# A change to a kernel

A Trainium2 kernel in Tile for eight cores. Each change is traced through the code before it is run; then its result is given, and at the end why.

## The inputs

From the reference program:

~~~python
kernel_name = 'mk_adj_resnorm_d2_adj_r2_90cfc2'
~~~

The reference program's inputs, by name, type and shape, before any split over the cores:

~~~text
x: bfloat16 [4096, 128]
adj: bfloat16 [4096, 4096]
L0_gnn_x2: bfloat16 [4096, 128]
L0_gnn_eps1: bfloat16 [1]
L0_gnn_eps2: bfloat16 [1]
L0_gnn_W1: bfloat16 [3, 128, 128]
L0_gnn_b1: bfloat16 [3, 128]
L0_gnn_W2: bfloat16 [3, 128, 128]
L0_gnn_b2: bfloat16 [3, 128]
L0_gnn_Wm: bfloat16 [128, 256]
L0_gnn_bm: bfloat16 [128]
L1_gnn_gcn_w: bfloat16 [128, 128]
L1_gnn_gcn_b: bfloat16 [128]
L1_gnn_ln_g: bfloat16 [128]
L1_gnn_ln_b: bfloat16 [128]
L1_gnn_w_in: bfloat16 [128, 512]
L1_gnn_conv_w: bfloat16 [256, 4]
L1_gnn_conv_b: bfloat16 [256]
L1_gnn_w_xp: bfloat16 [256, 40]
L1_gnn_w_dt: bfloat16 [8, 256]
L1_gnn_b_dt: bfloat16 [256]
L1_gnn_A_log: bfloat16 [256, 16]
L1_gnn_D_skip: bfloat16 [256]
L1_gnn_w_out: bfloat16 [256, 128]
~~~

## The kernel

This version passes the check below. Lines that stand in the diff are not repeated here, as marked.

~~~python
import concourse.bass as bass
from concourse import mybir
from concourse.masks import make_identity
BF = mybir.dt.bfloat16
F32 = mybir.dt.float32
AF = mybir.ActivationFunctionType
ALU = mybir.AluOpType
# ... lines 8 to 15 stand in the diff
def kernel(tc, ins, outs):
    nc = tc.nc
# ... lines 18 to 24 stand in the diff
        tc.tile_pool(name="wk", bufs=2) as wk,
        tc.tile_pool(name="ps", bufs=1, space=bass.MemoryType.PSUM) as ps,
    ):
        def mm(o, l, r, st=True, sp=True):
# ... lines 29 to 99 stand in the diff
        cen_m = cst.tile([128, 128], BF, name="cen_m")
        nc.vector.tensor_tensor(cen_m[:], ident[:], mean_m[:], ALU.subtract)
        eighth = cst.tile([128, 128], BF, name="eighth")
        nc.vector.memset(eighth[:], 0.125)
        epsc = cst.tile([128, 1], F32, name="epsc")
        nc.vector.memset(epsc[:], EPS)
        hmask = cst.tile([128, 8], F32, name="hmask")
        nc.vector.memset(hmask[:], 1.0)
# ... lines 108 to 223 stand in the diff
                    else:
                        nc.vector.tensor_scalar(h[:], pl[:], 0.0, None, ALU.max)
                    hs[t] = h
            pl = ps.tile([128, 128], F32, name="pl", tag="c", bufs=2)
# ... lines 228 to 259 stand in the diff
            mm(pc[:], cen_m[:], hr[:])
            sq = wk.tile([128, W], BF, name="sq")
# ... lines 262 to 415 stand in the diff
~~~

## The check

Each version is built for the chip and then run in the instruction-level simulator with its race detector on. The run must end, and the outputs must be finite and agree with the reference within bounds. A version can fail by a data race, a semaphore race, a deadlock, NaN or inf, wrong values, a read of memory that it has not written, or a refusal by the build. The simulator fills memory that was never written with NaN and refuses most reads of bytes that still belong to an earlier tile. Tile gives a tile its slot at its first write; tiles of one tag take their slots in the order in which the code first writes them, while other ready work may be reordered; a deadlock over slots is found when the kernel is built. The race detector takes semaphore waits and drains, with what follows from them, as order. Queue order serves between TensorE's matmuls and transposes, except in the row-tile case below; on another engine it does not order a compute instruction's write after an earlier compute instruction's read, whatever the distance. It also counts as data races, when nothing orders them, two engines on one PSUM bank and 32-partition quadrant, reads included; two matmuls from different row tiles of one tiling mode into one bank and quadrant; and two Pool instructions in which different Q7 cores both read or both write the same 16 partitions, the cores being counted from each operand's start partition. A wait on an engine's compute instruction covers its earlier compute instructions. Most reads of SBUF or PSUM bytes last written under another tensor's name are refused, padding included.

## Change 1, to the kernel above

~~~diff
--- before.py
+++ after.py
@@ -8,8 +8,9 @@
 GROUP = [list(range(8))]
 N = 4096
 KB = 32
-NS = 4
-W = 131
+NS = 2
+W = 259
+OD, EV = 2, 131
 EPS = 1e-5
 def input_shard_spec():
     return {}
@@ -18,7 +19,7 @@
     out = outs[0]
     pid_s = nc.sync.partition_id()
     pid_v = nc.vector.partition_id()
-    pid_a = nc.scalar.partition_id()
+    pid_g = nc.gpsimd.partition_id()
     with (
         tc.tile_pool(name="cst", bufs=1) as cst,
         tc.tile_pool(name="big", bufs=1) as big,
@@ -29,71 +30,73 @@
             nc.tensor.matmul(o, l, r, start=st, stop=sp)
         nc.scalar.preload_act_table_set("natural_log_exp_and_others")
         adj = ins["adj"]
-        adj_n = [big.tile([128, N], BF, name="adjn", bufs=3) for j in range(NS)]
-        def load_adj(j, pieces):
+        adj_v = adj[:, :].rearrange("(b p two) k -> b two p k", p=128, two=2)
+        adj_n = [big.tile([128, N], BF, name="adjn", bufs=3) for _ in range(2 * NS)]
+        def load_adj(i, pieces):
             w = N // pieces
-            for i in range(pieces):
+            for c in range(pieces):
                 nc.sync.dma_start(
-                    out=adj_n[j][:, i * w:(i + 1) * w],
-                    in_=adj[bass.ds(pid_s * 128 + j * 1024, 128), i * w:(i + 1) * w],
+                    out=adj_n[i][:, c * w:(c + 1) * w],
+                    in_=adj_v[bass.ds(pid_s + (i // 2) * 8, 1), i % 2, :, c * w:(c + 1) * w].rearrange("u p k -> (u p) k"),
                 )
-        xk = big.tile([128, KB, 128], BF, name="xk")
-        x2k = big.tile([128, KB, 128], BF, name="x2k")
-        halo = big.tile([12, N], BF, name="halo")
-        load_adj(0, 2)
-        nc.sync.dma_start(out=xk[:], in_=ins["x"][:, :].rearrange("(kb p) f -> p kb f", p=128))
+        xk = big.tile([128, 16, 2, 128], BF, name="xk")
+        x2k = big.tile([128, 16, 2, 128], BF, name="x2k")
+        halo = big.tile([6, N], BF, name="halo")
+        xr = cst.tile([128, NS, 2, 128], BF, name="xr")
+        x_v = ins["x"][:, :].rearrange("(b p two) f -> p b two f", p=128, two=2)
+        load_adj(0, 4)
+        nc.sync.dma_start(out=xk[:], in_=x_v)
+        nc.sync.dma_start(out=x2k[:], in_=ins["L0_gnn_x2"][:, :].rearrange("(b p two) f -> p b two f", p=128, two=2))
         load_adj(1, 1)
-        nc.sync.dma_start(out=x2k[:], in_=ins["L0_gnn_x2"][:, :].rearrange("(kb p) f -> p kb f", p=128))
         load_adj(2, 1)
         load_adj(3, 1)
-        wrap = nc.sync.snap((pid_s * 128 + (N - 3)) % N)
+        wrap = nc.sync.snap((pid_s * 256 + (N - 3)) % N)
         nc.sync.dma_start(out=halo[0:3, :], in_=adj[bass.ds(wrap, 3), :])
-        for j in range(1, NS):
-            nc.sync.dma_start(out=halo[3 * j:3 * j + 3, :], in_=adj[bass.ds(pid_s * 128 + (j * 1024 - 3), 3), :])
-        xr = cst.tile([128, NS, 128], BF, name="xr")
-        for j in range(NS):
-            nc.sync.dma_start(out=xr[:, j, :], in_=ins["x"][bass.ds(pid_s * 128 + j * 1024, 128), :])
+        nc.sync.dma_start(out=halo[3:6, :], in_=adj[bass.ds(pid_s * 256 + 2045, 3), :])
+        ident = cst.tile([128, 128], BF, name="ident")
+        make_identity(nc, ident[:])
+        gd = nc.gpsimd.dma_start
         w_nat = cst.tile([128, 8, 128], BF, name="w_nat")
         for t, name in enumerate(("L0_gnn_W1", "L0_gnn_W2")):
-            nc.scalar.dma_start(out=w_nat[:, 3 * t:3 * t + 3, :], in_=ins[name][:, :, :].rearrange("l o f -> o l f"))
-        nc.scalar.dma_start(out=w_nat[:, 6:8, :], in_=ins["L0_gnn_Wm"][:, :].rearrange("o (t f) -> o t f", t=2))
+            gd(out=w_nat[:, 3 * t:3 * t + 3, :], in_=ins[name][:, :, :].rearrange("l o f -> o l f"))
+        gd(out=w_nat[:, 6:8, :], in_=ins["L0_gnn_Wm"][:, :].rearrange("o (t f) -> o t f", t=2))
         OFF_B1, OFF_B2, OFF_BM, OFF_GB, OFF_CB, OFF_DT = 0, 384, 768, 896, 1024, 1280
         brow = cst.tile([128, 1536], BF, name="brow")
         nc.vector.memset(brow[:], 0.0)
         for o, n, name in ((OFF_B1, 384, "L0_gnn_b1"), (OFF_B2, 384, "L0_gnn_b2")):
-            nc.scalar.dma_start(out=brow[0:1, o:o + n], in_=ins[name][:, :].rearrange("(u l) o -> u (l o)", u=1))
-        for o, n, name in ((OFF_BM, 128, "L0_gnn_bm"), (OFF_GB, 128, "L1_gnn_gcn_b"), (OFF_CB, 256, "L1_gnn_conv_b"), (OFF_DT, 256, "L1_gnn_b_dt")):
-            nc.scalar.dma_start(out=brow[0:1, o:o + n], in_=ins[name][:].rearrange("(u o) -> u o", u=1))
+            gd(out=brow[0:1, o:o + n], in_=ins[name][:, :].rearrange("(u l) o -> u (l o)", u=1))
         eps_b = cst.tile([128, 2], BF, name="eps_b")
         for t, name in enumerate(("L0_gnn_eps1", "L0_gnn_eps2")):
-            nc.scalar.dma_start(out=eps_b[:, t:t + 1], in_=ins[name][:].rearrange("(u o) -> u o", u=1).to_broadcast([128, 1]))
+            gd(out=eps_b[:, t:t + 1], in_=ins[name][:].rearrange("(u o) -> u o", u=1).to_broadcast([128, 1]))
+        for j in range(NS):
+            nc.sync.dma_start(
+                out=xr[:, j, :, :],
+                in_=ins["x"][:, :].rearrange("(b p two) f -> b p two f", p=128, two=2)[bass.ds(pid_s + j * 8, 1)].rearrange("u p two f -> (u p) two f"),
+            )
+        for o, n, name in ((OFF_BM, 128, "L0_gnn_bm"), (OFF_GB, 128, "L1_gnn_gcn_b"), (OFF_CB, 256, "L1_gnn_conv_b"), (OFF_DT, 256, "L1_gnn_b_dt")):
+            gd(out=brow[0:1, o:o + n], in_=ins[name][:].rearrange("(u o) -> u o", u=1))
         gcn_w = cst.tile([128, 128], BF, name="gcn_w")
-        nc.scalar.dma_start(out=gcn_w[:], in_=ins["L1_gnn_gcn_w"][:, :])
+        gd(out=gcn_w[:], in_=ins["L1_gnn_gcn_w"][:, :])
         lng_b = cst.tile([128, 2], BF, name="lng_b")
         for t, name in enumerate(("L1_gnn_ln_g", "L1_gnn_ln_b")):
-            nc.scalar.dma_start(out=lng_b[:, t:t + 1], in_=ins[name][:].rearrange("(p o) -> p o", o=1))
+            gd(out=lng_b[:, t:t + 1], in_=ins[name][:].rearrange("(p o) -> p o", o=1))
         w_in = cst.tile([128, 512], BF, name="w_in")
-        nc.scalar.dma_start(out=w_in[:], in_=ins["L1_gnn_w_in"][:, :])
+        gd(out=w_in[:], in_=ins["L1_gnn_w_in"][:, :])
         cw_b = cst.tile([128, 2, 4], BF, name="cw_b")
-        nc.scalar.dma_start(out=cw_b[:], in_=ins["L1_gnn_conv_w"][:, :].rearrange("(a p) k -> p a k", p=128))
+        gd(out=cw_b[:], in_=ins["L1_gnn_conv_w"][:, :].rearrange("(a p) k -> p a k", p=128))
         w_xp = cst.tile([128, 2, 40], BF, name="w_xp")
-        nc.scalar.dma_start(out=w_xp[:], in_=ins["L1_gnn_w_xp"][:, :].rearrange("(a p) k -> p a k", p=128))
+        gd(out=w_xp[:], in_=ins["L1_gnn_w_xp"][:, :].rearrange("(a p) k -> p a k", p=128))
         w_dt = cst.tile([8, 256], BF, name="w_dt")
-        nc.scalar.dma_start(out=w_dt[:], in_=ins["L1_gnn_w_dt"][:, :])
+        gd(out=w_dt[:], in_=ins["L1_gnn_w_dt"][:, :])
         dsk_b = cst.tile([128, 2], BF, name="dsk_b")
-        nc.scalar.dma_start(out=dsk_b[:], in_=ins["L1_gnn_D_skip"][:].rearrange("(a p) -> p a", p=128))
+        gd(out=dsk_b[:], in_=ins["L1_gnn_D_skip"][:].rearrange("(a p) -> p a", p=128))
         w_out = cst.tile([128, 2, 128], BF, name="w_out")
-        nc.scalar.dma_start(out=w_out[:], in_=ins["L1_gnn_w_out"][:, :].rearrange("(a p) o -> p a o", p=128))
+        gd(out=w_out[:], in_=ins["L1_gnn_w_out"][:, :].rearrange("(a p) o -> p a o", p=128))
         alog_b = cst.tile([128, 4], BF, name="alog_b")
-        alog_v = ins["L1_gnn_A_log"][:, :].rearrange("(a c h d) n -> c (d n) (a) h", a=2, c=8, h=2)
+        alog_v = ins["L1_gnn_A_log"][:, :].rearrange("(a c h d) n -> c (d n) a h", a=2, c=8, h=2)
         for a in range(2):
-            nc.scalar.dma_start(
-                out=alog_b[:, 2 * a:2 * a + 2],
-                in_=alog_v[bass.ds(pid_a, 1), :, a, :].rearrange("u p h -> (u p) h"),
-            )
-        ident = cst.tile([128, 128], BF, name="ident")
-        make_identity(nc, ident[:])
-        ones = cst.tile([128, 128], BF, name="ones")
+            gd(out=alog_b[:, 2 * a:2 * a + 2], in_=alog_v[bass.ds(pid_g, 1), :, a, :].rearrange("u p h -> (u p) h"))
+        ones = cst.tile([128, W], BF, name="ones")
         nc.vector.memset(ones[:], 1.0)
         mean_m = cst.tile([128, 128], BF, name="mean_m")
         nc.vector.memset(mean_m[:], 1.0 / 128)
@@ -108,116 +111,137 @@
         nc.vector.memset(hmask[:, 0:1], 0.0)
         hm = cst.tile([128, 1], F32, name="hm")
         nc.vector.tensor_copy(hm[:], hmask[:, bass.ds(pid_v, 1)])
+        states = [cst.tile([128, 2 + NS * 1024], BF, name=f"state{q}") for q in range(4)]
+        for q in range(4):
+            nc.vector.memset(states[q][:, 0:2], 0.0)
+        cas = [cst.tile([128, 514], BF, name=f"cas{i}") for i in range(4)]
+        for c in cas:
+            nc.vector.memset(c[:, 0:1], 0.0)
+            nc.vector.memset(c[:, 513:514], 0.0)
+        xs_dt = [cst.tile([128, 8, 128], BF, name=f"xsdt{j}") for j in range(NS)]
+        for t in xs_dt:
+            nc.vector.memset(t[64:128].rearrange("p r m -> p (r m)"), 0.0)
+        xs_du = [cst.tile([32, 8, 256], BF, name=f"xsdu{j}") for j in range(NS)]
+        bcs = [cst.tile([128, 4, 8, 128], BF, name=f"bcs{j}") for j in range(NS)]
+        w_t = cst.tile([128, 8, 128], BF, name="w_t")
         twoeps = cst.tile([128, 2], F32, name="twoeps")
-        nc.vector.tensor_scalar(twoeps[:], eps_b[:], 2.0, None, ALU.add)
-        lng = cst.tile([128, 2], F32, name="lng")
-        nc.vector.tensor_copy(lng[:], lng_b[:])
-        dsk = cst.tile([128, 2], F32, name="dsk")
-        nc.vector.tensor_copy(dsk[:], dsk_b[:])
-        cw = cst.tile([128, 2, 4], F32, name="cw")
-        nc.vector.tensor_copy(cw[:], cw_b[:])
-        a_sc = cst.tile([128, 4], F32, name="a_sc")
-        nc.scalar.activation(a_sc[:], alog_b[:], AF.Exp)
-        nc.vector.tensor_scalar(a_sc[:], a_sc[:], -1.0, None, ALU.mult)
+        xb = cst.tile([128, NS, 2, 128], F32, name="xb")
+        def setup_l0():
+            nc.vector.tensor_scalar(twoeps[:], eps_b[:], 2.0, None, ALU.add)
+            pt = ps.tile([128, 8, 128], BF, name="pt", tag="c", bufs=2)
+            for i in range(8):
+                nc.tensor.transpose(pt[:, i, :], w_nat[:, i, :], ident[:])
+            nc.scalar.copy(w_t[:], pt[:])
+        def setup_res():
+            bm_ps = ps.tile([128, 128], F32, name="bm_ps", tag="c", bufs=2)
+            mm(bm_ps[:], ones[:, 0:128], brow[:, OFF_BM:OFF_BM + 128])
+            for j in range(NS):
+                nc.vector.tensor_tensor(xb[:, j], xr[:, j], bm_ps[:].unsqueeze(1).to_broadcast([128, 2, 128]), ALU.add)
         e0 = cst.tile([128, 4, 128], BF, name="e0")
         e1 = cst.tile([128, 4, 128], BF, name="e1")
         es = cst.tile([128, 4, 128], BF, name="es")
-        for t, e in ((0, e0), (1, e1)):
-            nc.gpsimd.tensor_copy(
-                e[:].rearrange("p q (d n) -> p (q d) n", n=16),
-                ident[:, 32 * t:32 * t + 32].unsqueeze(2).to_broadcast([128, 32, 16]),
-            )
-        nc.gpsimd.tensor_add(es[:], e0[:], e1[:])
         rsel = cst.tile([128, 2, 4, 128], BF, name="rsel")
-        for t, e in ((0, e0), (1, e1)):
-            pt = ps.tile([128, 4, 128], BF, name="pt", tag="t", bufs=2)
-            for q in range(4):
-                nc.tensor.transpose(pt[:, q, :], e[:, q, :], ident[:])
-            nc.vector.tensor_copy(rsel[:, t, :, :], pt[:])
-        w_t = cst.tile([128, 8, 128], BF, name="w_t")
-        pt = ps.tile([128, 8, 128], BF, name="pt", tag="t", bufs=2)
-        for i in range(8):
-            nc.tensor.transpose(pt[:, i, :], w_nat[:, i, :], ident[:])
-        nc.vector.tensor_copy(w_t[:], pt[:])
+        a_sc = cst.tile([128, 4], F32, name="a_sc")
+        lng = cst.tile([128, 2], F32, name="lng")
+        dsk = cst.tile([128, 2], F32, name="dsk")
+        cw = cst.tile([128, 2, 4], F32, name="cw")
         diag = cst.tile([128, 4, 2, 128], BF, name="diag")
         w_k = cst.tile([128, 4, 2, 128], BF, name="w_k")
-        for k in range(4):
+        xdt_t = cst.tile([8, 2, 128], BF, name="xdt_t")
+        w_c = cst.tile([128, 2, 256], BF, name="w_c")
+        w_bc = cst.tile([128, 2, 2, 128], BF, name="w_bc")
+        def setup_l1():
+            nc.vector.tensor_copy(lng[:], lng_b[:])
+            nc.vector.tensor_copy(dsk[:], dsk_b[:])
+            nc.vector.tensor_copy(cw[:], cw_b[:])
+            for k in range(4):
+                for a in range(2):
+                    nc.vector.tensor_scalar(diag[:, k, a, :], ident[:], cw[:, a, k:k + 1], None, ALU.mult)
+            for k in range(4):
+                pk = ps.tile([128, 2, 128], F32, name="pk", tag="c", bufs=2)
+                for a in range(2):
+                    mm(pk[:, a, :], ones[:, 0:128], diag[:, k, a, :])
+                nc.vector.tensor_tensor(w_k[:, k, :, :], pk[:], w_in[:, 0:256].rearrange("p (a c) -> p a c", a=2), ALU.mult)
+            pt = ps.tile([8, 2, 128], BF, name="pt8", tag="c", bufs=2)
             for a in range(2):
-                nc.vector.tensor_scalar(diag[:, k, a, :], ident[:], cw[:, a, k:k + 1], None, ALU.mult)
-        for k in range(4):
-            pk = ps.tile([128, 2, 128], F32, name="pk", tag="c", bufs=2)
+                nc.tensor.transpose(pt[:, a, :], w_xp[:, a, 0:8], ident[:])
+            nc.vector.tensor_copy(xdt_t[:], pt[:])
+            pk = ps.tile([128, 2, 256], F32, name="pk2", tag="c", bufs=2)
             for a in range(2):
-                mm(pk[:, a, :], ones[:], diag[:, k, a, :])
-            nc.vector.tensor_tensor(w_k[:, k, :, :], pk[:], w_in[:, 0:256].rearrange("p (a c) -> p a c", a=2), ALU.mult)
-        pt = ps.tile([8, 2, 128], BF, name="pt8", tag="t", bufs=2)
-        for a in range(2):
-            nc.tensor.transpose(pt[:, a, :], w_xp[:, a, 0:8], ident[:])
-        xdt_t = cst.tile([8, 2, 128], BF, name="xdt_t")
-        nc.vector.tensor_copy(xdt_t[:], pt[:])
-        w_c = cst.tile([128, 2, 256], BF, name="w_c")
-        pk = ps.tile([128, 2, 256], F32, name="pk2", tag="c", bufs=2)
-        for a in range(2):
-            mm(pk[:, a, :], xdt_t[:, a, :], w_dt[:])
-        nc.vector.tensor_copy(w_c[:], pk[:])
-        w_bc = cst.tile([128, 2, 2, 128], BF, name="w_bc")
-        for t in range(2):
-            for a in range(2):
+                mm(pk[:, a, :], xdt_t[:, a, :], w_dt[:])
+            nc.vector.tensor_copy(w_c[:], pk[:])
+            for t in range(2):
+                for a in range(2):
+                    nc.gpsimd.tensor_copy(
+                        w_bc[:, a, t, :].rearrange("p (d n) -> p d n", n=16),
+                        w_xp[:, a, 8 + 16 * t:24 + 16 * t].unsqueeze(1).to_broadcast([128, 8, 16]),
+                    )
+        def setup_scan():
+            nc.scalar.activation(a_sc[:], alog_b[:], AF.Exp)
+            nc.vector.tensor_scalar(a_sc[:], a_sc[:], -1.0, None, ALU.mult)
+            for t, e in ((0, e0), (1, e1)):
                 nc.gpsimd.tensor_copy(
-                    w_bc[:, a, t, :].rearrange("p (d n) -> p d n", n=16),
-                    w_xp[:, a, 8 + 16 * t:24 + 16 * t].unsqueeze(1).to_broadcast([128, 8, 16]),
+                    e[:].rearrange("p (a h) (d n) -> p a (h d) n", a=2, n=16),
+                    ident[:, 0:64].rearrange("p (a e c) -> p e a c", a=2, e=2)[:, t].unsqueeze(3).to_broadcast([128, 2, 16, 16]),
                 )
-        bm_ps = ps.tile([128, 128], F32, name="bm_ps", tag="c", bufs=2)
-        mm(bm_ps[:], ones[:], brow[:, OFF_BM:OFF_BM + 128])
-        xb = cst.tile([128, NS, 128], F32, name="xb")
-        nc.vector.tensor_tensor(xb[:], xr[:], bm_ps[:].unsqueeze(1).to_broadcast([128, NS, 128]), ALU.add)
+            nc.gpsimd.tensor_add(es[:], e0[:], e1[:])
+            for t, e in ((0, e0), (1, e1)):
+                pt = ps.tile([128, 4, 128], BF, name="pt", tag="c", bufs=2)
+                for q in range(4):
+                    nc.tensor.transpose(pt[:, q, :], e[:, q, :], ident[:])
+                nc.vector.tensor_copy(rsel[:, t, :, :], pt[:])
         adj_t = big.tile([128, KB, NS * W], BF, name="adj_t")
-        x_new = cst.tile([128, NS, 128], BF, name="x_new")
-        x_all = big.tile([128, KB, 128], BF, name="x_all")
-        g0 = ps.tile([128, W], F32, name="g0", tag="g0")
-        g1 = ps.tile([128, 3 * W], F32, name="g1", tag="g1")
-        def layer_norm(src, dst):
-            st = wk.tile([128, 6], F32, name="st")
-            nc.vector.bn_stats(st[:], src)
-            mv = wk.tile([128, 2], F32, name="mv")
-            nc.vector.bn_aggr(mv[:], st[:])
-            lv = wk.tile([128, 1], F32, name="lv")
-            nc.scalar.activation(lv[:], mv[:, 1:2], AF.Ln, bias=epsc[:])
-            rs = wk.tile([128, 1], F32, name="rs")
-            nc.scalar.activation(rs[:], lv[:], AF.Exp, scale=-0.5)
-            nc.vector.tensor_scalar(dst, src, mv[:, 0:1], rs[:], ALU.subtract, ALU.mult)
-        def l1_products(jj, which):
+        x_new = cst.tile([128, NS, 2, 128], BF, name="x_new")
+        x_all = big.tile([128, 16, 2, 128], BF, name="x_all")
+        g_ps = [ps.tile([128, W], F32, name=f"g{j}", tag=f"g{j}") for j in range(NS)]
+        def layer_norm(srcs, dsts):
+            n = len(srcs)
+            mv = wk.tile([128, n, 2], F32, name="mv")
+            for i, src in enumerate(srcs):
+                st = wk.tile([128, 6], F32, name="st")
+                nc.vector.bn_stats(st[:], src)
+                nc.vector.bn_aggr(mv[:, i, :], st[:])
+            lv = wk.tile([128, n, 1], F32, name="lv")
+            nc.scalar.activation(lv[:], mv[:, :, 1:2], AF.Ln, bias=epsc[:])
+            nc.scalar.activation(lv[:], lv[:], AF.Exp, scale=-0.5)
+            for i in range(n):
+                nc.vector.tensor_scalar(dsts[i], srcs[i], mv[:, i, 0:1], lv[:, i, :], ALU.subtract, ALU.mult)
+        def l1_products(i, j):
             for r in range(8):
-                kb = jj * 8 + r
-                if which == 0:
-                    mm(g0[:], x_all[:, kb, :], adj_t[:, kb, 0:W], kb == 0, kb == KB - 1)
-                else:
-                    mm(g1[:], x_all[:, kb, :], adj_t[:, kb, W:NS * W], kb == 0, kb == KB - 1)
-        for j in range(NS):
-            ax = ps.tile([128, 2, 512], F32, name="ax", tag="ax")
+                b, two = (i // 2) * 8 + r, i % 2
+                mm(g_ps[j][:], x_all[:, b, two, :], adj_t[:, 2 * b + two, j * W:(j + 1) * W], i == 0 and r == 0, i == 3 and r == 7)
+        def l0_tile(i):
+            j, two = i // 2, i % 2
+            c0 = j * W + (EV, OD)[two]
             for b in range(4):
                 pt = ps.tile([128, 8, 128], BF, name="pt", tag="t", bufs=2)
-                for i in range(8):
-                    kb = b * 8 + i
-                    nc.tensor.transpose(pt[:, i, :], adj_n[j][:, kb * 128:(kb + 1) * 128], ident[:])
-                dst = adj_t[:, b * 8:(b + 1) * 8, j * W + 3:(j + 1) * W]
-                if b == 3:
+                for k in range(8):
+                    kb = b * 8 + k
+                    src = adj_n[i][:, (kb // 2) * 256:(kb // 2 + 1) * 256].rearrange("p (m two) -> p two m", two=2)[:, kb % 2, :]
+                    nc.tensor.transpose(pt[:, k, :], src, ident[:])
+                dst = adj_t[:, b * 8:(b + 1) * 8, c0:c0 + 128]
+                if b % 2:
                     nc.scalar.copy(dst, pt[:])
                 else:
                     nc.vector.tensor_copy(dst, pt[:])
+            ax = ps.tile([128, 2, 512], F32, name="ax", tag="ax")
             for t, xx in enumerate((xk, x2k)):
                 for kb in range(KB):
-                    mm(ax[:, t, 0:128], xx[:, kb, :], adj_t[:, kb, j * W + 3:(j + 1) * W], kb == 0, kb == KB - 1)
+                    mm(ax[:, t, 0:128], xx[:, kb // 2, kb % 2, :], adj_t[:, kb, c0:c0 + 128], kb == 0, kb == KB - 1)
+            return ax
+        def l0_chain(i, ax):
+            j, two = i // 2, i % 2
             hs = []
             for t in range(2):
                 h = wk.tile([128, 128], BF, name=f"h{t}", bufs=3)
                 nc.vector.tensor_scalar(h[:], ax[:, t, 0:128], twoeps[:, t:t + 1], None, ALU.mult)
                 hs.append(h)
-            for i in range(3):
+            for l in range(3):
                 for t in range(2):
                     pl = ps.tile([128, 128], F32, name="pl", tag="c", bufs=2)
-                    o = (OFF_B1, OFF_B2)[t] + i * 128
-                    mm(pl[:], brow[:, o:o + 128], ones[:], True, False)
-                    mm(pl[:], w_t[:, 3 * t + i, :], hs[t][:], False, True)
+                    o = (OFF_B1, OFF_B2)[t] + l * 128
+                    mm(pl[:], brow[:, o:o + 128], ones[:, 0:128], True, False)
+                    mm(pl[:], w_t[:, 3 * t + l, :], hs[t][:], False, True)
                     h = wk.tile([128, 128], BF, name=f"h{t}", bufs=3)
                     if t == 0:
                         nc.scalar.activation(h[:], pl[:], AF.Relu)
@@ -228,32 +252,51 @@
             for t in range(2):
                 mm(pl[:], hs[t][:], w_t[:, 6 + t, :], t == 0, t == 1)
             pre = wk.tile([128, 128], F32, name="pre")
-            nc.vector.tensor_tensor(pre[:], pl[:], xb[:, j, :], ALU.add)
-            layer_norm(pre[:], x_new[:, j, :])
-            dst = x_all[:, j * 8:(j + 1) * 8, :]
+            nc.vector.tensor_tensor(pre[:], pl[:], xb[:, j, two, :], ALU.add)
+            layer_norm([pre[:]], [x_new[:, j, two, :]])
+            dst = x_all[:, j * 8:(j + 1) * 8, two, :]
             with tc.collective(replica_groups=GROUP, shared_outs=[dst], sems=1) as cc:
                 (sem,) = cc.sems
-                inc = cc.remote_dma_broadcast_einops(dst, x_new[:, j, :], remote_sem=sem, repeat="R p f -> S p R f")
+                inc = cc.remote_dma_broadcast_einops(dst, x_new[:, j, two, :], remote_sem=sem, repeat="R p f -> S p R f")
                 cc.wait_inc(sem, inc, acquire=[dst])
-        pt = ps.tile([128, KB, 12], BF, name="pth", tag="t", bufs=2)
+        ax = l0_tile(0)
+        setup_l0()
+        setup_res()
+        l0_chain(0, ax)
+        ax = l0_tile(1)
+        l0_chain(1, ax)
+        setup_l1()
+        ax = l0_tile(2)
+        l0_chain(2, ax)
+        setup_scan()
+        pt = ps.tile([128, KB, 6], BF, name="pth", tag="t", bufs=2)
         for kb in range(KB):
-            nc.tensor.transpose(pt[:, kb, :], halo[:, kb * 128:(kb + 1) * 128], ident[0:12, 0:12])
+            src = halo[:, (kb // 2) * 256:(kb // 2 + 1) * 256].rearrange("p (m two) -> p two m", two=2)[:, kb % 2, :]
+            nc.tensor.transpose(pt[:, kb, :], src, ident[0:6, 0:6])
         for j in range(NS):
-            nc.vector.tensor_copy(adj_t[:, :, j * W:j * W + 3], pt[:, :, 3 * j:3 * j + 3])
-        for jj in range(NS):
-            l1_products(jj, 0)
-            l1_products(jj, 1)
-        gt = cst.tile([128, NS * W], BF, name="gt")
-        nc.scalar.copy(gt[:, 0:W], g0[:])
-        nc.vector.tensor_copy(gt[:, W:NS * W], g1[:])
-        zg = cst.tile([128, NS, 2, 128], BF, name="zg")
-        skip = cst.tile([128, NS, 2, 128], BF, name="skip")
-        slab = []
-        bcs = []
+            nc.vector.tensor_copy(adj_t[:, :, j * W:j * W + 1], pt[:, :, 3 * j:3 * j + 1])
+            nc.vector.tensor_copy(adj_t[:, :, j * W + 1:j * W + 2], pt[:, :, 3 * j + 2:3 * j + 3])
+            nc.vector.tensor_copy(adj_t[:, :, j * W + EV - 1:j * W + EV], pt[:, :, 3 * j + 1:3 * j + 2])
+        ax = l0_tile(3)
+        l0_chain(3, ax)
+        for i in range(4):
+            l1_products(i, 0)
+            l1_products(i, 1)
+        zg = cst.tile([128, NS, 2, 2, 128], BF, name="zg")
+        skip = cst.tile([128, NS, 2, 2, 128], BF, name="skip")
+        def silu(pz, dst):
+            ev = wk.tile([128, 2, 256], F32, name="ev")
+            nc.vector.tensor_scalar(ev[:], pz[:], -40.0, None, ALU.max)
+            nc.scalar.activation(ev[:], ev[:], AF.Exp, scale=-1.0)
+            nc.scalar.activation(ev[:], ev[:], AF.Ln, bias=1.0)
+            nc.scalar.activation(ev[:], ev[:], AF.Exp, scale=-1.0)
+            nc.vector.tensor_tensor(dst, pz[:], ev[:], ALU.mult)
         def chain(j):
+            gt = wk.tile([128, W], BF, name="gt")
+            nc.scalar.copy(gt[:], g_ps[j][:])
             ph = ps.tile([128, W], F32, name="ph", tag="c", bufs=2)
-            mm(ph[:], brow[:, OFF_GB:OFF_GB + 128], ones_w[:], True, False)
-            mm(ph[:], gcn_w[:], gt[:, j * W:(j + 1) * W], False, True)
+            mm(ph[:], brow[:, OFF_GB:OFF_GB + 128], ones[:], True, False)
+            mm(ph[:], gcn_w[:], gt[:], False, True)
             hr = wk.tile([128, W], BF, name="hr")
             nc.scalar.activation(hr[:], ph[:], AF.Relu)
             pc = ps.tile([128, W], F32, name="pc", tag="c", bufs=2)
@@ -262,154 +305,165 @@
             nc.scalar.activation(sq[:], pc[:], AF.Square)
             pv = ps.tile([128, W], F32, name="pv", tag="c", bufs=2)
             mm(pv[:], mean_m[:], sq[:])
-            lv = wk.tile([128, W], F32, name="lvw")
-            nc.scalar.activation(lv[:], pv[:], AF.Ln, bias=epsc[:])
             rs = wk.tile([128, W], F32, name="rsw")
-            nc.scalar.activation(rs[:], lv[:], AF.Exp, scale=-0.5)
+            nc.scalar.activation(rs[:], pv[:], AF.Ln, bias=epsc[:])
+            nc.scalar.activation(rs[:], rs[:], AF.Exp, scale=-0.5)
             hn = wk.tile([128, W], BF, name="hn")
             nc.vector.tensor_tensor(hn[:], pc[:], rs[:], ALU.mult)
             h = wk.tile([128, W], BF, name="hln")
             nc.vector.tensor_scalar(h[:], hn[:], lng[:, 0:1], lng[:, 1:2], ALU.mult, ALU.add)
             if j == 0:
-                nc.vector.tensor_scalar(h[:, 0:3], h[:, 0:3], hm[:], None, ALU.mult)
-            pz = ps.tile([128, 4, 128], F32, name="pz", tag="c", bufs=2)
+                nc.vector.tensor_scalar(h[:, 0:2], h[:, 0:2], hm[:], None, ALU.mult)
+                nc.vector.tensor_scalar(h[:, EV - 1:EV], h[:, EV - 1:EV], hm[:], None, ALU.mult)
+            taps = ((OD - 2, EV - 1, OD - 1, EV), (EV - 1, OD - 1, EV, OD))
+            px = ps.tile([128, 2, 2, 128], F32, name="px", tag="c", bufs=2)
             for a in range(2):
-                mm(pz[:, a, :], brow[:, OFF_CB + a * 128:OFF_CB + (a + 1) * 128], ones[:], True, False)
-                for k in range(4):
-                    mm(pz[:, a, :], w_k[:, k, a, :], h[:, k:k + 128], False, k == 3)
-            for a in range(2):
-                mm(pz[:, 2 + a, :], w_in[:, 256 + a * 128:384 + a * 128], h[:, 3:W])
-            ev = wk.tile([128, 4, 128], F32, name="ev")
-            nc.vector.tensor_scalar(ev[:], pz[:], -40.0, None, ALU.max)
-            nc.scalar.activation(ev[:], ev[:], AF.Exp, scale=-1.0)
-            nc.scalar.activation(ev[:], ev[:], AF.Ln, bias=1.0)
-            nc.scalar.activation(ev[:], ev[:], AF.Exp, scale=-1.0)
-            u = wk.tile([128, 2, 128], BF, name="u")
-            nc.vector.tensor_tensor(u[:], pz[:, 0:2, :], ev[:, 0:2, :], ALU.mult)
-            nc.vector.tensor_tensor(zg[:, j, :, :], pz[:, 2:4, :], ev[:, 2:4, :], ALU.mult)
-            pd = ps.tile([128, 4, 128], F32, name="pd", tag="c", bufs=2)
+                for e in range(2):
+                    mm(px[:, a, e, :], brow[:, OFF_CB + a * 128:OFF_CB + (a + 1) * 128], ones[:, 0:128], True, False)
+                    for k in range(4):
+                        mm(px[:, a, e, :], w_k[:, k, a, :], h[:, taps[e][k]:taps[e][k] + 128], False, k == 3)
+            u = wk.tile([128, 2, 2, 128], BF, name="u")
+            silu(px[:].rearrange("p a e m -> p a (e m)"), u[:].rearrange("p a e m -> p a (e m)"))
+            pd = ps.tile([128, 2, 256], F32, name="pd", tag="c", bufs=2)
+            uf = u[:].rearrange("p a e m -> p a (e m)")
             for o in range(2):
-                mm(pd[:, o, :], brow[:, OFF_DT + o * 128:OFF_DT + (o + 1) * 128], ones[:], True, False)
-                for a in range(2):
-                    mm(pd[:, o, :], w_c[:, a, o * 128:(o + 1) * 128], u[:, a, :], False, a == 1)
+                mm(pd[:, o, :], brow[:, OFF_DT + o * 128:OFF_DT + (o + 1) * 128], ones[:, 0:256], True, False)
+                for a in range(2):
+                    mm(pd[:, o, :], w_c[:, a, o * 128:(o + 1) * 128], uf[:, a, :], False, a == 1)
+            pbc = ps.tile([128, 2, 256], F32, name="pbc", tag="c", bufs=2)
             for t in range(2):
                 for a in range(2):
-                    mm(pd[:, 2 + t, :], w_bc[:, a, t, :], u[:, a, :], a == 0, a == 1)
-            av = wk.tile([128, 2, 128], F32, name="av")
-            nc.scalar.activation(av[:], pd[:, 0:2, :], AF.Abs)
+                    mm(pbc[:, t, :], w_bc[:, a, t, :], uf[:, a, :], a == 0, a == 1)
+            bcb = wk.tile([128, 4, 128], BF, name="bcb")
+            nc.vector.tensor_copy(bcb[:], pbc[:].rearrange("p t (e m) -> p (t e) m", e=2))
+            av = wk.tile([128, 2, 256], F32, name="av")
+            nc.scalar.activation(av[:], pd[:], AF.Abs)
             nc.scalar.activation(av[:], av[:], AF.Exp, scale=-1.0)
             nc.scalar.activation(av[:], av[:], AF.Ln, bias=1.0)
-            sb = wk.tile([128, 4, 2, 64], BF, name="sb")
-            sb_dt = sb[:, 0:2, :, :].rearrange("p e a m -> p a m e")
-            nc.vector.scalar_tensor_tensor(
-                sb_dt, pd[:, 0:2, :].rearrange("p a (m e) -> p a m e", e=2), 0.0,
-                av[:].rearrange("p a (m e) -> p a m e", e=2), ALU.max, ALU.add)
-            for e in range(2):
-                nc.vector.tensor_tensor(sb[:, 2 + e, :, :], sb[:, e, :, :], u[:].rearrange("p a (m e) -> p e a m", e=2)[:, e], ALU.mult)
-            bcb = wk.tile([128, 4, 64], BF, name="bcb")
-            nc.vector.tensor_copy(bcb[:].rearrange("p (t e) m -> p t m e", e=2), pd[:, 2:4, :].rearrange("p t (m e) -> p t m e", e=2))
-            xs = wk.tile([128, 8, 64], BF, name="xs")
-            bc = wk.tile([128, 4, 8, 64], BF, name="bc")
-            with tc.collective(replica_groups=GROUP, shared_outs=[xs[:], bc[:]], sems=1) as cc:
+            sdt = wk.tile([128, 2, 2, 128], BF, name="sdt")
+            nc.vector.scalar_tensor_tensor(sdt[:].rearrange("p a e m -> p a (e m)"), pd[:], 0.0, av[:], ALU.max, ALU.add)
+            sdu = wk.tile([128, 2, 2, 128], BF, name="sdu")
+            nc.vector.tensor_tensor(sdu[:], sdt[:], u[:], ALU.mult)
+            dt_d, du_d, bc_d = xs_dt[j][0:64, :, :], xs_du[j][:], bcs[j][:]
+            with tc.collective(replica_groups=GROUP, shared_outs=[dt_d, du_d, bc_d], sems=1) as cc:
                 (sem,) = cc.sems
-                i1 = cc.remote_dma_broadcast_einops(
-                    xs[:], sb[:].rearrange("p g a m -> p (g a) m"), remote_sem=sem,
+                inc = cc.remote_dma_broadcast_einops(
+                    dt_d, sdt[:].rearrange("p a e m -> p (a e) m"), remote_sem=sem,
                     rearrange="R (S c) g m -> S (g c) R m", sizes=dict(S=8))
-                i2 = cc.remote_dma_broadcast_einops(bc[:], bcb[:], remote_sem=sem, repeat="R p g m -> S p g R m")
-                cc.wait_inc(sem, i1 + i2, acquire=[xs[:], bc[:]])
-            slab.append(xs)
-            bcs.append(bc)
-            pr = wk.tile([128, 64], BF, name="pr")
+                inc += cc.remote_dma_broadcast_einops(
+                    du_d, sdu[:].rearrange("p a e m -> p a (e m)"), remote_sem=sem,
+                    rearrange="R (S c) a f -> S (a c) R f", sizes=dict(S=8))
+                inc += cc.remote_dma_broadcast_einops(bc_d, bcb[:], remote_sem=sem, repeat="R p g m -> S p g R m")
+                cc.wait_inc(sem, inc, acquire=[dt_d, du_d, bc_d])
+            pz = ps.tile([128, 2, 2, 128], F32, name="pz", tag="c", bufs=2)
+            for a in range(2):
+                for e in range(2):
+                    c0 = (EV, OD)[e]
+                    mm(pz[:, a, e, :], w_in[:, 256 + a * 128:384 + a * 128], h[:, c0:c0 + 128])
+            silu(pz[:].rearrange("p a e m -> p a (e m)"), zg[:, j].rearrange("p a e m -> p a (e m)"))
+            pr = wk.tile([128, 128], BF, name="pr")
             nc.gpsimd.tensor_tensor(pr[:], bcb[:, 0, :], bcb[:, 2, :], ALU.mult)
-            pcb = ps.tile([128, 64], F32, name="pcb", tag="c", bufs=2)
+            pcb = ps.tile([128, 128], F32, name="pcb", tag="c", bufs=2)
             mm(pcb[:], eighth[:], pr[:])
             for a in range(2):
-                nc.gpsimd.tensor_scalar(skip[:, j, a, :], u[:, a, :], dsk[:, a:a + 1], 0.0, ALU.mult, ALU.add)
-            tcb = wk.tile([128, 2, 64], BF, name="tcb")
-            nc.vector.tensor_tensor(tcb[:], sb[:, 2, :, :], pcb[:].unsqueeze(1).to_broadcast([128, 2, 64]), ALU.mult)
-            ske = skip[:, j, :, :].rearrange("p a (m e) -> p e a m", e=2)[:, 0]
-            nc.gpsimd.tensor_tensor(ske, ske, tcb[:], ALU.add)
-        ones_w = cst.tile([128, W], BF, name="ones_w")
-        nc.vector.memset(ones_w[:], 1.0)
-        states = [cst.tile([128, 2 + NS * 512], BF, name=f"state{q}") for q in range(4)]
-        for q in range(4):
-            nc.vector.memset(states[q][:, 0:2], 0.0)
-        cas = [cst.tile([128, 514], BF, name=f"cas{i}") for i in range(4)]
-        for c in cas:
-            nc.vector.memset(c[:, 0:1], 0.0)
-            nc.vector.memset(c[:, 513:514], 0.0)
-        def scan_slab(j):
-            xs, bc = slab[j], bcs[j]
-            yp = ps.tile([128, 512], F32, name="yp", tag="g1")
-            bflat = bc[:].rearrange("p g r m -> p g (r m)")
-            xf = xs[:].rearrange("p r m -> p (r m)")
-            for q in range(4):
-                ur = wk.tile([128, 2, 512], BF, name="ur", bufs=3)
-                for e in range(2):
-                    lo = 64 + 32 * e + 8 * q
-                    nc.sync.dma_start(out=ur[:, e, :], in_=xf[lo:lo + 8, :].unsqueeze(1).to_broadcast([8, 16, 512]))
-                pa = ps.tile([128, 2, 512], F32, name="pa", tag="ax")
-                mm(pa[:, 0, :], e0[:, q, :], xf)
-                mm(pa[:, 1, :], e1[:, q, :], xf)
-                psm = ps.tile([128, 512], F32, name="psm", tag="g0")
-                mm(psm[:], es[:, q, :], xf)
-                a01 = wk.tile([128, 2, 512], BF, name="a01")
-                nc.scalar.activation(a01[:], pa[:], AF.Exp, scale=a_sc[:, q:q + 1])
-                ap = wk.tile([128, 512], F32, name="ap")
-                nc.scalar.activation(ap[:], psm[:], AF.Exp, scale=a_sc[:, q:q + 1])
-                bb = wk.tile([128, 2, 512], BF, name="bb")
-                nc.vector.tensor_tensor(bb[:], ur[:], bflat[:, 0:2, :], ALU.mult)
-                w = wk.tile([128, 512], BF, name="w")
-                nc.gpsimd.tensor_tensor(w[:], bb[:, 0, :], a01[:, 1, :], ALU.mult)
-                ca = cas[(j * 4 + q) % 4]
-                nc.gpsimd.tensor_tensor(ca[:, 1:513], bflat[:, 2, :], a01[:, 0, :], ALU.mult)
-                pb = ps.tile([128, 512], F32, name="pb", tag="t", bufs=2)
-                mm(pb[:], ident[:], bb[:, 1, :], True, False)
-                mm(pb[:], ident[:], w[:], False, True)
-                st = states[q]
-                o = j * 512
-                init = 0.0 if j == 0 else st[:, o + 1:o + 2]
-                nc.vector.tensor_tensor_scan(st[:, o + 2:o + 514], ap[:], pb[:], init, ALU.mult, ALU.add)
-                y0 = wk.tile([128, 514], BF, name="y0")
-                nc.vector.tensor_tensor(y0[:], ca[:], st[:, o:o + 514], ALU.mult)
-                y1 = wk.tile([128, 512], BF, name="y1")
-                nc.vector.tensor_tensor(y1[:], bflat[:, 3, :], st[:, o + 2:o + 514], ALU.mult)
-                mm(yp[:], rsel[:, 0, q, :], y0[:, 1:513], q == 0, False)
-                mm(yp[:], rsel[:, 1, q, :], y1[:], False, q == 3)
-            ys = wk.tile([64, 512], BF, name="ys")
-            nc.scalar.copy(ys[:], yp[0:64, :])
-            yr = wk.tile([128, 2, 2, 64], BF, name="yr")
+                nc.gpsimd.tensor_scalar(skip[:, j, a], u[:, a], dsk[:, a:a + 1], 0.0, ALU.mult, ALU.add)
+            tcb = wk.tile([128, 2, 128], BF, name="tcb")
+            nc.vector.tensor_tensor(tcb[:], sdu[:, :, 0, :], pcb[:].unsqueeze(1).to_broadcast([128, 2, 128]), ALU.mult)
+            nc.gpsimd.tensor_tensor(skip[:, j, :, 0, :], skip[:, j, :, 0, :], tcb[:], ALU.add)
+        def scan_in(j, hf, q):
+            r0 = 4 * hf
+            xf = xs_dt[j][:, r0:r0 + 4, :].rearrange("p r m -> p (r m)")
+            ur = wk.tile([128, 4, 2, 128], BF, name="ur", bufs=4)
+            nc.sync.dma_start(
+                out=ur[:].rearrange("p r e m -> p (r e m)"),
+                in_=xs_du[j][8 * q:8 * q + 8, r0:r0 + 4, :].rearrange("p r f -> p (r f)").unsqueeze(1).to_broadcast([8, 16, 1024]))
+            pa = ps.tile([128, 2, 512], F32, name="pa", tag="ax")
+            mm(pa[:, 0, :], e0[:, q, :], xf)
+            mm(pa[:, 1, :], e1[:, q, :], xf)
+            psm = ps.tile([128, 512], F32, name="psm", tag="g0")
+            mm(psm[:], es[:, q, :], xf)
+            a01 = wk.tile([128, 2, 512], BF, name="a01")
+            nc.scalar.activation(a01[:], pa[:], AF.Exp, scale=a_sc[:, q:q + 1])
+            ap = wk.tile([128, 512], F32, name="ap")
+            nc.scalar.activation(ap[:], psm[:], AF.Exp, scale=a_sc[:, q:q + 1])
+            bb = wk.tile([128, 2, 512], BF, name="bb")
+            nc.vector.tensor_tensor(
+                bb[:].rearrange("p e (r m) -> p e r m", r=4), ur[:].rearrange("p r e m -> p e r m"),
+                bcs[j][:, 0:2, r0:r0 + 4, :], ALU.mult)
+            w = wk.tile([128, 512], BF, name="w")
+            nc.gpsimd.tensor_tensor(w[:], bb[:, 0, :], a01[:, 1, :], ALU.mult)
+            ca = cas[q]
+            nc.gpsimd.tensor_tensor(ca[:, 1:513], bcs[j][:, 2, r0:r0 + 4, :].rearrange("p r m -> p (r m)"), a01[:, 0, :], ALU.mult)
+            return ap, bb, w, ca
+        def scan_out(j, hf, q, parts, yp):
+            ap, bb, w, ca = parts
+            pb = ps.tile([128, 512], F32, name="pb", tag="t", bufs=2)
+            mm(pb[:], ident[:], bb[:, 1, :], True, False)
+            mm(pb[:], ident[:], w[:], False, True)
+            st = states[q]
+            o = (2 * j + hf) * 512
+            init = 0.0 if o == 0 else st[:, o + 1:o + 2]
+            nc.vector.tensor_tensor_scan(st[:, o + 2:o + 514], ap[:], pb[:], init, ALU.mult, ALU.add)
+            y1 = wk.tile([128, 512], BF, name="y1")
+            c1 = bcs[j][:, 3, 4 * hf:4 * hf + 4, :].rearrange("p r m -> p (r m)")
+            nc.vector.tensor_tensor(y1[:], c1, st[:, o + 2:o + 514], ALU.mult)
+            mm(yp[:], rsel[:, 1, q, :], y1[:], q == 0, False)
+            y0 = wk.tile([128, 514], BF, name="y0")
+            nc.vector.tensor_tensor(y0[:], ca[:], st[:, o:o + 514], ALU.mult)
+            mm(yp[:], rsel[:, 0, q, :], y0[:, 1:513], False, q == 3)
+        ys = {}
+        yps = {}
+        def scan_steps():
+            steps = [(j, hf, q) for j in range(NS) for hf in range(2) for q in range(4)]
+            pend = []
+            for s in steps:
+                if s == (1, 0, 0):
+                    pass
+                pend.append((s, scan_in(*s)))
+                if len(pend) > 1:
+                    yield from out_step(pend.pop(0))
+            while pend:
+                yield from out_step(pend.pop(0))
+        def out_step(item):
+            (j, hf, q), parts = item
+            if q == 0:
+                yps[0] = ps.tile([128, 512], F32, name="yp", tag="g1")
+            scan_out(j, hf, q, parts, yps[0])
+            if q == 3:
+                if hf == 0:
+                    ys[j] = wk.tile([64, 8, 128], BF, name="ys")
+                nc.scalar.copy(ys[j][:, 4 * hf:4 * hf + 4, :].rearrange("p r m -> p (r m)"), yps[0][0:64, :])
+            yield (j, hf, q)
+        def finish(j):
+            yr = wk.tile([128, 4, 128], BF, name="yr")
             with tc.collective(replica_groups=GROUP, shared_outs=[yr[:]], sems=1) as cc:
                 (sem,) = cc.sems
-                inc = 0
-                for e in range(2):
-                    for a in range(2):
-                        inc += cc.remote_dma_broadcast_einops(
-                            yr[:, e, a, :], ys[32 * e + 16 * a:32 * e + 16 * a + 16, :].rearrange("c (s m) -> c s m", s=8),
-                            remote_sem=sem, rearrange="R c S m -> S (R c) m")
+                inc = cc.remote_dma_broadcast_einops(
+                    yr[:], ys[j][:], remote_sem=sem, rearrange="R (g c) S m -> S (R c) g m", sizes=dict(g=4))
                 cc.wait_inc(sem, inc, acquire=[yr[:]])
-            return yr
-        def finish(j, yr):
-            yg = wk.tile([128, 2, 128], BF, name="yg")
-            yv = yr[:].rearrange("p e a m -> p a m e")
-            nc.vector.tensor_tensor(yg[:].rearrange("p a (m e) -> p a m e", e=2), yv,
-                                    skip[:, j, :, :].rearrange("p a (m e) -> p a m e", e=2), ALU.add)
-            nc.vector.tensor_tensor(yg[:], yg[:], zg[:, j, :, :], ALU.mult)
-            po = ps.tile([128, 128], F32, name="po", tag="c", bufs=2)
-            for a in range(2):
-                mm(po[:], yg[:, a, :], w_out[:, a, :], a == 0, a == 1)
-            pre = wk.tile([128, 128], F32, name="pre")
-            nc.vector.tensor_tensor(pre[:], po[:], x_new[:, j, :], ALU.add)
-            fo = wk.tile([128, 128], BF, name="fo")
-            layer_norm(pre[:], fo[:])
-            fa = wk.tile([128, 8, 128], BF, name="fa")
+            yg = wk.tile([128, 2, 2, 128], BF, name="yg")
+            nc.vector.tensor_tensor(yg[:], yr[:].rearrange("p (a e) m -> p a e m", e=2), skip[:, j], ALU.add)
+            nc.vector.tensor_tensor(yg[:], yg[:], zg[:, j], ALU.mult)
+            po = ps.tile([128, 2, 128], F32, name="po", tag="c", bufs=2)
+            for e in range(2):
+                for a in range(2):
+                    mm(po[:, e, :], yg[:, a, e, :], w_out[:, a, :], a == 0, a == 1)
+            pre = wk.tile([128, 2, 128], F32, name="pre2")
+            nc.vector.tensor_tensor(pre[:], po[:], x_new[:, j], ALU.add)
+            fo = wk.tile([128, 2, 128], BF, name="fo")
+            layer_norm([pre[:, e, :] for e in range(2)], [fo[:, e, :] for e in range(2)])
+            fa = wk.tile([128, 8, 256], BF, name="fa")
             with tc.collective(replica_groups=GROUP, shared_outs=[fa[:]], sems=1) as cc:
                 (sem,) = cc.sems
-                inc = cc.remote_dma_broadcast_einops(fa[:], fo[:], remote_sem=sem, repeat="R p f -> S p R f")
+                inc = cc.remote_dma_broadcast_einops(fa[:], fo[:].rearrange("p e f -> p (e f)"), remote_sem=sem, repeat="R p f -> S p R f")
                 cc.wait_inc(sem, inc, acquire=[fa[:]])
-            nc.sync.dma_start(out=out[j * 1024:(j + 1) * 1024, :].rearrange("(r p) f -> p r f", p=128), in_=fa[:])
-        for j in range(NS):
-            chain(j)
-        for j in range(NS):
-            yr = scan_slab(j)
-            finish(j, yr)
+            nc.sync.dma_start(
+                out=out[j * 2048:(j + 1) * 2048, :].rearrange("(r p two) f -> p r (two f)", p=128, two=2), in_=fa[:])
+        chain(0)
+        chained = finished = False
+        for j, hf, q in scan_steps():
+            if (j, hf, q) == (0, 0, 1):
+                chain(1)
+            if (j, hf, q) == (1, 0, 1):
+                finish(0)
+        finish(1)
~~~

### Trace

**1. The diff by hunks.**
- Constants: `NS` 4→2, `W` 131→259, and `OD, EV = 2, 131` are new.
- Loads: four `adjn` tiles over three slots, rows split by parity. `xk`, `x2k` and `xr` are reshaped, `halo` has 6 rows, and the weights move to `gd` (GpSimd).
- Setup: `xs_dt`, `xs_du` and `bcs` are now `cst` tiles, and setup sits in functions on PSUM tag "c".
- L0: `l0_tile`/`l0_chain` run four times, with strided transposes and `x_all` by parity. Halo columns are copied to 0, 1 and 130 of each `W`.
- L1: `g_ps[0..1]` on tags "g0"/"g1". `chain(j)` handles 256 positions with `taps`, three broadcasts share one semaphore, and `pz` is separate.
- Scan: `scan_in`/`scan_out` are software-pipelined with `pend`; `yp` is on "g1", `psm` on "g0", `ur` has bufs=4.
- `finish` and the main loop: `chain(1)` and `finish(0)` are called between scan steps. `fa` is [128, 8, 256].

**2. Parity indices.** Does adjacency match `x_all`? For `kb`, `src` takes columns 256·(kb//2) + 2m + kb%2. kb=0 gives 0, 2, …; kb=17 gives 2049, 2051, …; kb=31 gives 3841, …, 4095. `l1_products` pairs `x_all[:, b, two, :]` with `adj_t[:, 2 * b + two, …]`, the same nodes. First product i=0, r=0 has start, and last i=3, r=7 has stop. Consistent.

**3. Halo and taps.** Columns 0, 1 and 130 receive halo rows 3j, 3j+2 and 3j+1, that is s = -3, -1 and -2. Even output s=2m needs -3, -2, -1, 0, and `(OD - 2, EV - 1, OD - 1, EV)` gives columns 0, 130, 1, 131. Odd output uses 130, 1, 131, 2. The largest column is 131+127 = 258, inside W. For j=0, `h[:, 0:2]` and `h[:, EV - 1:EV]` are masked. The wrap for pid 0 reads rows 4093..4095, in bounds. The conv is right.

**4. Scan layout.** `dt_d` row is (a e)·16+c = 32a+16e+c. `e` selects ident column 32a+16t+8h+d, the same. Rows 64..127 of `xs_dt` are set by `nc.vector.memset(t[64:128]…, 0.0)`, so the 128-row matmul reads no unwritten bytes. `xs_du` row 16a+c equals 8q+d with q=2a+h. `ur` as (r e m), viewed e r m, meets `bcs[j][:, 0:2, r0:r0+4, :]` with shapes [2, 4, 128]. State offsets o are 0, 512, 1024 and 1536, last write to column 2049 of 2050. `ca` columns 0 and 513 are preset. `yr` partition 16R+c with g=(a e) matches `skip[:, j]`. Values agree.

**5. PSUM space.** Tag "c" 2 banks, "t" 2, "ax" 4 KiB = 2, "g0" 1, "g1" 1: eight. `px`, `pd`, `pbc` and `pz` are each 2 KiB, one bank. It fits exactly.

**6. Slot "g1".** Could `yp` stop `chain(1)`? Steps: `scan_in(0,0,0)`, `scan_in(0,0,1)`, then `out_step` for q=0 writes `yp` before `chain(1)` appears in the code. `g_ps[1]` still holds the only "g1" slot. Its last reader is `nc.scalar.copy(gt[:], g_ps[j][:])` in `chain(1)`. That copy needs only finished `l1_products` and the second of two `gt` slots, nothing from `yp`. It is ready work that may go ahead, so no cycle closes from this.

**7. Tag "c" in `chain`.** The order is ph, pc, pv, px, pd, pbc, pz, pcb. `pv` takes the slot of `ph`, `px` that of `pv` after the `Ln`, `pd` that of `pc` after `hn`, `pbc` that of `px` after `u`, and `pz` that of `pd` after `sdt` or that of `pbc` after `bcb`. Each release precedes its successor in code.

**8. Fourth adjacency tile.** `load_adj(3, 1)` waits for the transposes of `l0_tile(0)`. These read `adj_n[0]` and `ident` only, and their `pt` slots on tag "t" come free with the copies into `adj_t`; `xk` and `x2k` are loaded ahead on sync. `xr` is wanted only in `setup_res`. No cycle.

**9. SBUF space: does the growth fit?** Pools `cst`, `big` and `wk` are all open together, and tags reserve bufs × size. `bcs` was 2×4096 bytes of `wk` and is now 2×8192 in `cst`; `xs` was 2×1024 and is now 2×2048 plus 2×4096. That is large enough to sum per partition.

`big`: `adjn` 3×8192 = 24576; `xk`, `x2k`, `halo`, `x_all` 4×8192 = 32768; `adj_t` 32×518×2 = 33152. Total 90496.

`cst`: `states` 4×4100 = 16400; `cas` 4×1028 = 4112; `xs_dt` 4096; `xs_du` 8192; `bcs` 16384; subtotal 49184. `brow` 3072, `w_nat` 2048, `w_t` 2048, `xb` 2048, `rsel` 2048, `diag` 2048, `w_k` 2048, `zg` 2048, `skip` 2048: 19456. `e0`, `e1`, `es` 3072; `xr`, `x_new`, `w_in`, `w_c`, `w_bc` 5120; `w_dt`, `w_out`, `xdt_t` 1536; `ones` 518; five 256-byte matrices 1280; `w_xp` 160. Total about 80326 without the tiny tiles.

**10. The `wk` part.** With two slots unless stated:
- `h0`, `h1` (3 each) 1536; `pre` 1024; `gt`, `hr`, `sq`, `hn`, `hln` 5180; `rsw` 2072: 9812.
- `ev` 4096, `av` 4096, `u` 2048, `bcb` 2048, `sdt` 2048, `sdu` 2048, `pr` 512, `tcb` 1024: 17920.
- `ur` 4×2048 = 8192; `a01`, `ap`, `bb` 12288; `w`, `y1`, `y0` 6152: 26632.
- `ys` 4096, `yr` 2048, `yg` 2048, `pre2` 2048, `fo` 1024, `fa` 8192: 19456.

Total 73820. All three: 90496 + 80326 + 73820 = 244642 bytes, 238.9 KiB. The Trainium skill's SBUF page gives 224 KiB of active memory per partition on trn2 and about 208 KiB usable after the DMA scratch. The excess is about 31 KiB over the usable size and 15 KiB over the physical one.

**11. Is the counting method sound?** The same count on the kernel before: `big` 90880, `cst` about 53100 (no `bcs`/`xs`, with the 1048-byte `gt`), `wk` about 61500 (`bc` 8192, `xs` 2048, `ur` 6144, `fa` 4096). That is about 205500 bytes, 200.7 KiB, under 208 KiB, which agrees with its passing. Growth of about 39 KB cannot fit in some 7 KiB of room. No printed line closes a pool early: `cst` and `wk` sit in one `with`, and the scan runs inside it.

**12. Weighing.** Layout, taps, PSUM banks and slot order hold. The certain fault is SBUF space: the three pools need about 239 KiB per partition. It is met while building, on every schedule, before any simulation. The only doubt is whether the allocator reserves less than tags × bufs, for example by reusing `cst` tiles that have died. The forecast is a refusal by the build for lack of SBUF space.

Verdict before the run: the build refuses it (chance of passing: 13 in 100).

### Result

The version was refused by the build.

~~~text
ValueError: Not enough space for pool "wk" with 72.625 kb per partition, max_allocated=0 in MemoryType.SB. There was 40.375 kb per partition left
Pool allocated at kernel.py:34
~~~

## Trying a fix

Steps 9 to 11 found this fault: SBUF space. The message puts numbers on it: "wk" asks for 72.625 kb, 40.375 kb is left after the pools before it, so 32.25 kb must go. The L0 buffers of "big" are dead by the scan, and their slots can serve `bcs`, `xs_du`, `ys` and `fa`.

~~~diff
--- before.py
+++ after.py
@@ -32,5 +32,5 @@
         adj = ins["adj"]
         adj_v = adj[:, :].rearrange("(b p two) k -> b two p k", p=128, two=2)
-        adj_n = [big.tile([128, N], BF, name="adjn", bufs=3) for _ in range(2 * NS)]
+        adj_n = [big.tile([128, N], BF, name="adjn", tag="adjn", bufs=3) for _ in range(2 * NS)]
         def load_adj(i, pieces):
             w = N // pieces
@@ -40,7 +40,7 @@
                     in_=adj_v[bass.ds(pid_s + (i // 2) * 8, 1), i % 2, :, c * w:(c + 1) * w].rearrange("u p k -> (u p) k"),
                 )
-        xk = big.tile([128, 16, 2, 128], BF, name="xk")
-        x2k = big.tile([128, 16, 2, 128], BF, name="x2k")
-        halo = big.tile([6, N], BF, name="halo")
+        xk = big.tile([128, 16, 2, 128], BF, name="xk", tag="xk")
+        x2k = big.tile([128, 16, 2, 128], BF, name="x2k", tag="x2k")
+        halo = big.tile([6, N], BF, name="halo", tag="halo", bufs=1)
         xr = cst.tile([128, NS, 2, 128], BF, name="xr")
         x_v = ins["x"][:, :].rearrange("(b p two) f -> p b two f", p=128, two=2)
@@ -122,6 +122,6 @@
         for t in xs_dt:
             nc.vector.memset(t[64:128].rearrange("p r m -> p (r m)"), 0.0)
-        xs_du = [cst.tile([32, 8, 256], BF, name=f"xsdu{j}") for j in range(NS)]
-        bcs = [cst.tile([128, 4, 8, 128], BF, name=f"bcs{j}") for j in range(NS)]
+        xs_du = [big.tile([32, 8, 256], BF, name=f"xsdu{j}", tag=("halo", "adjn")[j], bufs=(1, 3)[j]) for j in range(NS)]
+        bcs = [big.tile([128, 4, 8, 128], BF, name=f"bcs{j}", tag=("xk", "x2k")[j]) for j in range(NS)]
         w_t = cst.tile([128, 8, 128], BF, name="w_t")
         twoeps = cst.tile([128, 2], F32, name="twoeps")
@@ -432,5 +432,5 @@
             if q == 3:
                 if hf == 0:
-                    ys[j] = wk.tile([64, 8, 128], BF, name="ys")
+                    ys[j] = big.tile([64, 8, 128], BF, name="ys", tag="adjn", bufs=3)
                 nc.scalar.copy(ys[j][:, 4 * hf:4 * hf + 4, :].rearrange("p r m -> p (r m)"), yps[0][0:64, :])
             yield (j, hf, q)
@@ -453,5 +453,5 @@
             fo = wk.tile([128, 2, 128], BF, name="fo")
             layer_norm([pre[:, e, :] for e in range(2)], [fo[:, e, :] for e in range(2)])
-            fa = wk.tile([128, 8, 256], BF, name="fa")
+            fa = big.tile([128, 8, 256], BF, name="fa", tag="adjn", bufs=3)
             with tc.collective(replica_groups=GROUP, shared_outs=[fa[:]], sems=1) as cc:
                 (sem,) = cc.sems
~~~

Moving `bcs` and `xs_du` out of "cst" raises the room to 64.375 kb; moving `fa` and `ys` out of "wk" lowers its need to 60.625 kb, leaving 3.75 kb. Every new tenant is written whole before it is read, and first writes follow the last L0 use. The risks are a slot cycle on "adjn" and a second fault that the refusal hid, since nothing of this version has been simulated. Chance of passing: 70 in 100.

The patched version passed the check.

The pass confirms that the pools now fit and that the shared slots close no cycle; it was not run on a chip. The patch cures the fault for the check and keeps the change's layout. It leaves less slack in the slots: `ys` and `fa`, with two slots each before, now share "adjn" with `xs_du[1]`, which holds one of the three slots until the last scan reads. No run tested the individual moves alone.

## Why change 1 failed

The rule comes from the message: a pool is placed whole, with every tag at its `bufs` slots, and must fit in what the pools already open leave per partition. Before the change the slabs were smaller and the same three pools summed to about 201 KiB, under the roughly 208 KiB that the SBUF page of the Trainium skill calls usable.

On a chip. The build refuses this version, so no program exists and nothing reaches a chip.

The trace in hindsight. The forecast of the trace was right, by the true cause. Steps 9 and 10 decided it: 90496 + 80326 + 73820 = 244642 bytes recounts. The size that the build gives for "wk" is 74368 bytes, 548 above the trace's 73820, which fits the small layer-norm tiles and padding left out of the sum.

Step 12's open doubt, whether `cst` tiles that have died are reused, is settled by the room that was left: 208 KiB less 40.375 is 167.625 KiB, or 171648 bytes, against the 90496 + 80326 = 170822 counted for "big" and "cst" without the tiny tiles. Dead tiles are not reused on their own. Reuse has to be written, as the patched version does by giving later tiles the tags of earlier ones. Steps 6 and 7 on slots "g1" and "c" are borne out, since the patched version keeps those lines and builds. For step 8 the load order is kept as well, though "adjn" now has later tenants.

To carry over. When a change widens tiles or moves them into a pool that lives to the end, add up slots times bytes for all pools open at once against the usable 208 KiB per partition, and check whether tiles of an earlier phase are still reserved then.
